# A change to a kernel

A Trainium2 kernel in raw Bass. Each change is traced through the code before it is run; then its result is given, and at the end why.

## The inputs

The reference program's inputs, by name, type and shape:

~~~text
x: float32 [6250, 128]
src: int32 [206250]
dst: int32 [206250]
edge_type_9: int32 [206250]
L0_gnn_W_msg: float32 [128, 128]
L0_gnn_b_msg: float32 [128]
L0_gnn_edge_embed: float32 [9, 128]
L0_gnn_W_ih: float32 [384, 128]
L0_gnn_W_hh: float32 [384, 128]
L0_gnn_b_ih: float32 [384]
L0_gnn_b_hh: float32 [384]
L1_gnn_fc_weight: float32 [128, 128]
L1_gnn_attn: float32 [1, 1, 128]
L1_gnn_eps: float32 [1]
~~~

## The kernel

This version passes the check below. Parts that the changes do not touch are left out, as marked.

~~~python
from contextlib import ExitStack, contextmanager
import concourse.bass as bass
from concourse import mybir
F32 = mybir.dt.float32
F16 = mybir.dt.float16
BF16 = mybir.dt.bfloat16
I32 = mybir.dt.int32
ALU = mybir.AluOpType
ACT = mybir.ActivationFunctionType
AX = mybir.AxisListType
RMAX = bass.bass_isa.ReduceOp.max
P = 128
CHUNK = 7
NC = 4
GROUP = CHUNK * NC
STEP = 4
NS = GROUP // STEP
# ... lines 18 to 20 left out
NODES = P
QUAD = 4
W = 6
CG = P // W
ROWS = CG * W
GB = ROWS // CG
BATCH = 7
RING = 2 * BATCH
CB = 3
GATHERED = 22
# ... lines 31 to 33 left out
def graph_layers(nc, x, src, dst, edge_type, W_msg, b_msg, edge_embed, W_ih, W_hh, b_ih, b_hh,
                 fc_weight, attn, eps, out):
    N, D = x.shape
    E = src.shape[0]
    NT = edge_embed.shape[0]
# ... lines 39 to 43 left out
    NTL = NQ * QUAD
    SPANS = -(-N // P)
    NPAD = NTL * NODES
# ... lines 47 to 49 left out
    BESIDE = GATHERED - 1
    CT = GC * GROUP
    CGN = CT // CG
    NBK = -(-CT // ROWS)
    CTX = NBK * P
    LO = P - NT
    HI = -(-N // LO)
    HW = HI * W
    PW = 3 * D + NT
    XROW = PW + 1
    WIDE = max(NPAD, NTL * D, HI * ROWS, 4 * CTX)
    assert CT == CGN * CG and CGN % 2 == 0 and BESIDE + 2 < CGN // 2 and (2 * CG) % RING == 0 and (2 * CG) % CB == 0
    assert N + P <= NPAD + 1 and HW <= 512 and PW <= 512 and NBK <= 16 and 3 * CTX <= NTL * D
    assert N * 2203 < 2 ** 24 and all(n * 2203 >> 18 == n // LO for n in range(N))
    rows = nc.dram_tensor("rows", [NPAD, 2 * D], F32).ap()
    parts = nc.dram_tensor("parts", [NPAD, 3 * D], BF16).ap()
    first_of = nc.dram_tensor("first_of", [1, P * KW], I32).ap()
    column_of = nc.dram_tensor("column_of", [1, P * KW], I32).ap()
    first_row = nc.dram_tensor("first_row", [1, P * KW], F32).ap()
# ... lines 69 to 74 stand in the diff
    with ExitStack() as whole:
        def sb(name, shape, dt, ctx=whole):
            return ctx.enter_context(nc.sbuf_tensor(name, shape, dt))
        def psum(name, shape, dt, ctx):
            return ctx.enter_context(nc.psum_tensor(name, shape, dt))
        def sem(name):
            return whole.enter_context(nc.semaphore(name))
        nodes = sb("nodes", [NODES, NTL, D], F32)
        work = sb("work", [P, WIDE], F32)
        sums = sb("sums", [P, max(NPAD, 4 * CTX)], F32)
        small_rows = sb("small_rows", [P, max(NPAD, HI * D)], F32)
        counts = small_rows[0:NT, :]
# ... lines 87 to 91 left out
        ident = sb("ident", [P, P], F32)
        ident_b = sb("ident_b", [P, P], BF16)
        wT = sb("wT", [P, 8, D], F32)
        table = sb("table", [NT, D], F32)
# ... lines 96 to 99 left out
        c_x = sb("c_x", [NODES, 1], F32)
        ones = sb("ones", [P, 1], F32)
        rdeg = sb("rdeg", [NODES, NTL], F32)
        stats = sb("stats", [NODES, QUAD, 6], F32)
        moments = sb("moments", [NODES, NTL, 2], F32)
        rstd = sb("rstd", [NODES, NTL], F32)
# ... lines 106 to 111 stand in the diff
            with eng.Fori(0, bodies) as k:
                yield k
        def node_of(eng, k):
            return eng.value_load(first_of[:, bass.ds(k, 1)], min_val=0, max_val=N - 1)
        def column(eng, k):
            return eng.value_load(column_of[:, bass.ds(k, 1)], min_val=0, max_val=TILES - GROUP)
# ... lines 118 to 120 left out
        x_parts = sb("x_parts", [P, HI, XROW], BF16, layer0)
        tab = sb("tab", [P, 3, max(NBK * ROWS, CT + CG)], F16, layer0)
        column_no = sb("column_no", [P, NBK, GB], F32, layer0)
        base_i = sb("base_i", [1, NBK, GB], I32, layer0)
        with ExitStack() as ph:
# ... lines 126 to 164 left out
            unit = sb("unit", [P, NG], F32, ph)
# ... lines 166 to 205 left out
            lo_cut = sem("lo_cut")
# ... lines 207 to 218 left out
            xf, xr = N // LO, N % LO
# ... lines 220 to 222 left out
            with nc.Block() as block:
                @block.sync
                def _(sp):
# ... lines 226 to 240 left out
                    if xr:
                        sp.dma_start(stage[0:xr, xf, :], x[xf * LO:N, :]).then_inc(stage_in[1], 16)
                    sp.wait_ge(pads_done, 3)
                    for tab_i, edges in ((dst_i, dst), (src_i, src), (type_i, edge_type)):
# ... lines 245 to 248 left out
                        at = full * P * GROUP
# ... lines 250 to 253 left out
                        if rl:
                            sp.dma_start(tab_i[rp:rp + 1, full * GROUP:full * GROUP + rl],
                                         edges[at + rp * GROUP:E].rearrange("(p j) -> p j", p=1)
# ... lines 257 to 263 left out
                    sp.dma_start(dst_left[CT:TILES, :].rearrange("t e -> (t e)").rearrange("(g p j) -> p g j", p=P,
                                                                                       j=GROUP),
                                 dst_t[:, CT:TILES].rearrange("p (g j) -> p g j", j=GROUP)).then_inc(left_out, 16)
                    sp.dma_start(dst_rows, dst_t[:]).then_inc(dst_out, 16)
# ... lines 268 to 273 stand in the diff
                    sp.wait_ge(left_out, 16 * (2 + (br > 0)))
                    sp.wait_ge(dst_out, 48)
                    sp.wait_ge(tables_out, 48)
                @block.gpsimd
                def _(pool):
# ... lines 279 to 282 left out
                    pool.memset(ident[:], 0.0).then_inc(zeroed, 1)
# ... lines 284 to 288 left out
                    pool.affine_select(out=head_of[:], in_=head_of[:], compare_op=ALU.not_equal, fill=1.0, base=0,
                                       pattern=[[-CG, GB], [0, CG]], channel_multiplier=1).then_inc(heads_done, 1)
# ... lines 291 to 304 left out
                def _(act):
# ... lines 306 to 327 left out
                    def cut_high(i):
                        b0, b1 = half_b[i]
                        act.wait_ge(stage_in[i], 16 * (1 + (i == 1 and xr > 0)))
                        act.copy(x_parts[0:LO, b0:b1, 0:D], stage[0:LO, b0:b1, :]).then_inc(hi_cut, 1)
                    def cut_mid(i):
                        b0, b1 = half_b[i]
                        act.wait_ge(rest_cut, i + 1)
                        act.copy(x_parts[0:LO, b0:b1, D:2 * D], stage[0:LO, b0:b1, :]).then_inc(mid_cut, 1)
                    act.wait_ge(w_turned, 8)
                    act.copy(wT[:, 0:4, :], w_ps[:, 0:4, :]).then_inc(w_copied, 1)
                    act.copy(wT[:, 4:8, :], w_ps[:, 4:8, :]).then_inc(w_copied, 1)
# ... lines 339 to 347 left out
                def _(pe):
# ... lines 349 to 354 left out
                    for i in range(8):
                        pe.transpose(w_ps[:, i, :], raw[:, i, :], ident[:]).then_inc(w_turned, 1)
# ... lines 357 to 366 left out
                    for g in range(GB):
                        mm = pe.matmul(small_ps[0:ROWS, 256 + g * NBK:256 + (g + 1) * NBK],
                                       spread_of[0:ROWS, g, :, :].rearrange("p t d -> p (t d)"),
                                       from_head[0:ROWS, :], start=True, stop=True)
                    mm.then_inc(head_summed, 1)
# ... lines 372 to 378 left out
                def _(dve):
# ... lines 380 to 400 left out
                    dve.scalar_tensor_tensor(out=row_f[:, 1:2], in0=row_i[:, 1:2], scalar=-float(W),
                                             in1=row_f[:, 0:1], op0=ALU.mult, op1=ALU.add).then_inc(coding, 1)
# ... lines 403 to 405 left out
                    dve.tensor_copy(x_parts[:, :, 3 * D:PW],
                                    ident[:, LO:P].unsqueeze(1).to_broadcast([P, HI, NT])).then_inc(parts_set, 1)
# ... lines 408 to 422 left out
                    dve.scalar_tensor_tensor(out=low_f, in0=high_i, scalar=-float(LO), in1=src_w,
                                             op0=ALU.mult, op1=ALU.add).then_inc(low_done, 1)
# ... lines 425 to 434 left out
                    dve.scalar_tensor_tensor(out=code_0, in0=high_i, scalar=float(W), in1=near,
                                             op0=ALU.mult, op1=ALU.add).then_inc(coding, 1)
# ... lines 437 to 460 left out
                    for i, (b0, b1) in enumerate(half_b):
                        dve.wait_ge(hi_cut, i + 1)
                        dve.tensor_tensor(stage[0:LO, b0:b1, :], stage[0:LO, b0:b1, :],
                                          x_parts[0:LO, b0:b1, 0:D], ALU.subtract).then_inc(rest_cut, 1)
# ... lines 465 to 479 left out
                    dve.tensor_tensor(far[:], far[:], dst_t[:, last], ALU.add).then_inc(prep, 1)
# ... lines 481 to 485 left out
                    for i, (b0, b1) in enumerate(half_b):
                        dve.wait_ge(mid_cut, i + 1)
                        dve.tensor_tensor(x_parts[0:LO, b0:b1, 2 * D:3 * D], stage[0:LO, b0:b1, :],
                                          x_parts[0:LO, b0:b1, D:2 * D], ALU.subtract).then_inc(lo_cut, 1)
# ... lines 490 to 495 left out
                    dve.tensor_tensor(span_f[:], ext_all[:, NG:2 * NG], ext_all[:, 0:NG], ALU.add).then_inc(prep, 1)
# ... lines 497 to 501 left out
                    dve.tensor_scalar(nwin[:], win_i[:], 1.0, None, ALU.add).then_inc(prep, 1)
                    dve.wait_ge(prep, 7)
                    dve.tensor_tensor_scan(upto[:], unit[:], nwin[:], 0.0, ALU.mult, ALU.add).then_inc(prep, 1)
# ... lines 505 to 522 left out
                    dve.tensor_reduce(of_k[:, 0, :], past[:], AX.X, ALU.add).then_inc(prep, 1)
# ... lines 524 to 528 left out
                    dve.tensor_reduce(of_k[:, 1, :], prod[:], AX.X, ALU.add).then_inc(prep, 1)
                    dve.wait_ge(prep, 15)
                    dve.tensor_reduce(of_k[:, 2, :], past[:], AX.X, ALU.add).then_inc(prep, 1)
                    dve.wait_ge(prep, 17)
                    dve.tensor_tensor(of_k[:, 2, :], k_f[:], of_k[:, 2, :], ALU.subtract).then_inc(prep, 1)
                    dve.tensor_scalar(of_k[:, 1, :], of_k[:, 1, :], low[:, 0:1], None, ALU.add).then_inc(prep, 1)
                    dve.wait_ge(prep, 19)
                    dve.scalar_tensor_tensor(out=first_k[:], in0=of_k[:, 2, :], scalar=float(P), in1=of_k[:, 1, :],
                                             op0=ALU.mult, op1=ALU.add).then_inc(prep, 1)
# ... lines 538 to 540 left out
                    dve.tensor_scalar(first_k[:], first_k[:], float(N - 1), None, ALU.min).then_inc(tables_done, 1)
# ... lines 542 to 544 left out
                    dve.scalar_tensor_tensor(out=first_k[:], in0=last_past[:], scalar=FAR, in1=first_k[:],
                                             op0=ALU.mult, op1=ALU.add).then_inc(tables_done, 1)
        with layer0 as ph:
            cols_sb = work[:, 0:HI * ROWS].bitcast(BF16).rearrange("p (u h c) -> p u h c", u=2, c=ROWS)
            left = sb("left", [P, RING, P], BF16, ph)
            right = sb("right", [P, RING, HW], BF16, ph)
            now = sb("now", [P, 2, 3, CG], F32, ph)
            turned_s = sb("turned_s", [P, 2, PW], F32, ph)
            place = sb("place", [P, 2, P], F32, ph)
# ... lines 554 to 570 stand in the diff
            now_done = sem("now_done")
            made = sem("made")
            counted = sem("counted")
            c_copied = sem("c_copied")
            applied = sem("applied")
            s_copied = sem("s_copied")
            place_done = sem("place_done")
# ... lines 578 to 583 stand in the diff
            body_taken = sem("body_taken")
            idx_in = [sem(f"idx_in0_{c}") for c in range(NC)]
# ... lines 586 to 601 stand in the diff
                trips = eng.value_load(trips_i[0:1, 0:1], min_val=1, max_val=2 * MAXB)
                with eng.Fori(0, trips) as k:
                    yield k
            @contextmanager
            def every_rest(eng):
                trips = eng.value_load(rest_i[0:1, 0:1], min_val=1, max_val=2 * MAXB)
                with eng.Fori(0, trips) as k:
                    yield k
# ... lines 610 to 621 stand in the diff
                    with every_left(sp) as k:
                        at_body = sp.snap(body, min_val=0, max_val=P * KW - 1)
                        col = column(sp, at_body)
                        sp.wait_ge(body_taken, k + 1)
                        sp.sem_inc(body_begun, 1)
                        sp.dma_start(dst_now[:], dst_left[bass.ds(col, GROUP), :].rearrange("t e -> (t e)")
                                     .rearrange("(p j) -> p j", j=GROUP)).then_inc(body_in, 16)
                        sp.dma_start(type_now[:], type_rows[:, bass.ds(col, GROUP)]).then_inc(body_in, 16)
                        sp.dma_start(first_now[:], first_row[:, bass.ds(at_body, 1)].to_broadcast([P, 1])
                                     ).then_inc(body_in, 16)
                        sp.dma_start(at_now[0:1, 0:1], first_of[:, bass.ds(at_body, 1)]).then_inc(body_in, 16)
                        for c in range(NC):
                            sp.wait_ge(summed, NC * k + c + 1)
                            sp.sem_inc(body_begun, 1)
                            sp.dma_start(idx[:, c, :], src_rows[:, bass.ds(col + c * CHUNK, CHUNK)]
                                         ).then_inc(idx_in[c], 16)
# ... lines 638 to 656 stand in the diff
                def _(dve):
                    def columns_of(g, h):
                        dve.tensor_copy(now[:, h, :, :], tab[:, :, bass.ds(CG * g, CG)]).then_inc(now_done, 1)
                    def add_group(g, at):
                        dve.wait_ge(posted, g + 3)
                        dve.wait_ge(added, 2 * g + 2)
                        dve.tensor_tensor(sums[:, bass.ds(at, P)], sums[:, bass.ds(at, P)], out_ps[:, 0:P], ALU.add
                                          ).then_inc(added, 1)
                        dve.tensor_tensor(counts[:, bass.ds(at, P)], counts[:, bass.ds(at, P)],
                                          out_ps[0:NT, P:2 * P], ALU.add).then_inc(added, 1)
                    def place_of(g, h):
                        dve.tensor_scalar(place[0:ROWS, h, :], iota_f[0:ROWS, :],
                                          column_no[0:ROWS, :, :].rearrange("p b g -> p (b g)")[:, bass.ds(g, 1)],
                                          None, ALU.is_equal).then_inc(place_done, 1)
                    def base_of(g):
                        return dve.value_load(base_i[:].rearrange("o b g -> o (b g)")[:, bass.ds(g, 1)],
                                              min_val=0, max_val=N - 1)
                    def begin_body(j, now_at):
                        dve.wait_ge(body_in, 64 * j + 64)
                        dve.wait_ge(hot_done, NC * j + 1)
                        dve.tensor_scalar(dl[:], dst_now[:], first_now[:], None, ALU.subtract).then_inc(dl_done, 1)
                        dve.sem_inc(body_begun, 1)
                        dve.reg_mov(now_at, dve.value_load(at_now[0:1, 0:1], min_val=0, max_val=N - 1))
                    def make_hot(j, c):
                        if c == 0:
# ... lines 682 to 688 stand in the diff
                            hot[:, c % 2, :, :],
                            iota_f[:].unsqueeze(1).to_broadcast([P, CHUNK, P]),
                            dl[:, c * CHUNK:(c + 1) * CHUNK].unsqueeze(2).to_broadcast([P, CHUNK, P]),
                            ALU.is_equal).then_inc(hot_done, 1)
                        if c == NC - 1:
# ... lines 694 to 706 stand in the diff
                    def make_pair(k, first, beside):
                        for h in range(2):
                            g = 2 * k + h
                            dve.wait_ge(now_done, g + 1)
                            if not (first and h == 0):
                                dve.sem_inc(at_begun, 1)
                            at = None if first else base_of(g - 2)
                            for t in range(CG):
                                n, s = 2 * CG * k + CG * h + t, (CG * h + t) % RING
                                if beside and CG * h + t == 0:
                                    begin_body(k - 1, body_at)
                                if beside and CG * h + t in HOT_AT:
# ... lines 719 to 733 left out
                                if t == 2 * BATCH - 1:
                                    if not (first and h == 0):
                                        dve.wait_ge(made, CG * g)
                                    columns_of(g + 1, 1 - h)
                            if not first:
                                add_group(g - 2, at)
                            if not (first and h == 0):
                                place_of(g - 1, 1 - h)
                    dve.sem_inc(added, 2)
# ... lines 743 to 749 stand in the diff
                    with dve.Fori(1, BESIDE + 1) as k:
                        make_pair(k, False, True)
                    with dve.Fori(BESIDE + 1, PAIRS) as k:
                        make_pair(k, False, False)
# ... lines 754 to 756 left out
                    add_body(BESIDE - 1, dve.snap(last_at, min_val=0, max_val=N - 1), CGN)
                    with every_rest(dve) as k:
                        j = k + BESIDE
                        begin_body(j, body_at)
                        for c in range(NC):
                            make_hot(j, c)
                        add_body(j, dve.snap(body_at, min_val=0, max_val=N - 1), CGN)
                @block.scalar
                def _(act):
                    def copy_sums(g, h):
# ... lines 767 to 787 stand in the diff
                                act.copy(cols_sb[:, h, :, t * W:(t + 1) * W],
                                         c_ps[:, (CG * h + t) % CB, 0:HW].rearrange("p (h d) -> p h d", d=W)
                                         ).then_inc(c_copied, 1)
                                if t == BLOCKS and not first:
# ... lines 792 to 798 stand in the diff
                        drain(k - 1)
                    with act.Fori(BESIDE + 1, PAIRS) as k:
                        copy_pair(k, False, False)
                    copy_sums(CGN - 2, 0)
# ... lines 803 to 810 stand in the diff
                    def apply(g, h, b0, b1):
                        for b in range(b0, b1):
                            mm = pe.matmul(span_ps[0:ROWS, h, 0:PW], cols_sb[:, h, b, :], x_parts[:, b, 0:PW],
                                           start=(b == 0), stop=(b == HI - 1))
                            if b == HI - 1:
                                mm.then_inc(applied, 1)
                    def ready(g):
                        pe.wait_ge(c_copied, CG * g + CG)
                        pe.wait_ge(s_copied, g + 1)
                    def post(g, h):
# ... lines 821 to 825 left out
                                      start=(i == 0), stop=(i == 2))
                        pe.matmul(out_ps[0:NT, P:2 * P], turned_s[0:ROWS, h, 3 * D:PW], place[0:ROWS, h, :],
                                  start=True, stop=True).then_inc(posted, 1)
                    def sum_tile(j, n):
# ... lines 830 to 844 stand in the diff
                            g = 2 * k + h
                            for t in range(CG):
                                n, s = 2 * CG * k + CG * h + t, (CG * h + t) % RING
                                pe.wait_ge(made, n + 1)
                                if not first or CG * h + t >= CB:
                                    pe.wait_ge(c_copied, n - CB + 1)
                                pe.matmul(c_ps[:, (CG * h + t) % CB, 0:HW], left[:, s, :], right[:, s, :],
                                          start=True, stop=True).then_inc(counted, 1)
                                if t >= BLOCKS and not (first and h == 0):
                                    if t == BLOCKS:
                                        ready(g - 1)
# ... lines 856 to 866 stand in the diff
                        count_pair(k, False, False)
                    ready(CGN - 1)
# ... lines 869 to 877 stand in the diff
            z_s = sb("z_s", [P, QN], F32, ph)
            n_s = sb("n_s", [P, QN], F32, ph)
            t_s = sb("t_s", [P, QN], F32, ph)
            d_s = sb("d_s", [P, QN], F32, ph)
            msg_ps = psum("msg_ps", [P, 512], F32, ph)
            r_ps = psum("r_ps", [P, 512], F32, ph)
            z_ps = psum("z_ps", [P, 512], F32, ph)
            i_ps = psum("i_ps", [P, 512], F32, ph)
            h_ps = psum("h_ps", [P, 512], F32, ph)
            xt_ps = psum("xt_ps", [P, 2, 512], F32, ph)
# ... lines 888 to 897 left out
            with nc.Block() as block:
# ... lines 899 to 924 left out
                def _(act):
                    act.sem_inc(xt_copied, 2)
                    for q in range(NQ):
                        act.wait_ge(xt_done, q + 1)
                        act.copy(work[:, q * QN:(q + 1) * QN], xt_ps[:, q % 2, 0:QN]).then_inc(xt_copied, 1)
                    act.sem_inc(msg_copied, 1)
                    act.sem_inc(z_done, 1)
                    with act.Fori(0, NQ) as q:
                        act.wait_ge(msg_done, q + 1)
                        act.wait_ge(gates, 3 * q + 3)
                        act.copy(msg[:], msg_ps[:, 0:QN]).then_inc(msg_copied, 1)
# ... lines 936 to 943 left out
                def _(dve):
                    dve.sem_inc(pre_done, 2)
                    dve.sem_inc(y_done, 4)
                    with dve.Fori(0, NQ) as q:
# ... lines 948 to 950 left out
                        dve.scalar_tensor_tensor(out=t_s[:], in0=h_ps[:, 0:QN], scalar=bhh[:, 2:3], in1=r_s[:],
                                                 op0=ALU.add, op1=ALU.mult).then_inc(pre_done, 1)
                        dve.wait_ge(pre_done, 2 * q + 3)
                        dve.tensor_tensor(t_s[:], t_s[:], i_ps[:, 0:QN], ALU.add).then_inc(pre_done, 1)
# ... lines 955 to 960 left out
                        dve.tensor_tensor(d_s[:], d_s[:], n_s[:], ALU.add).then_inc(y_done, 1)
                        dve.wait_ge(y_done, 4 * q + 7)
                        dve.tensor_tensor(work[:, cols], work[:, cols], d_s[:], ALU.add).then_inc(y_done, 1)
        with ExitStack() as ph:
# ... lines 965 to 971 left out
            with nc.Block() as block:
# ... lines 973 to 983 left out
                def _(act):
                    act.sem_inc(y_copied, 2)
                    for q in range(NQ):
                        act.wait_ge(y_turned, q + 1)
                        act.copy(nodes[:, q * QUAD:(q + 1) * QUAD, :], y_ps[:, q % 2, :, :]).then_inc(y_copied, 1)
# ... lines 989 to 991 left out
                def _(dve):
                    for q in range(NQ):
# ... lines 994 to 996 left out
                        for i in range(QUAD):
                            dve.bn_stats(stats[:, i, :], nodes[:, q * QUAD + i, :]).then_inc(stats_done, 1)
# ... lines 999 to 1002 left out
                    dve.tensor_scalar(rstd[:], moments[:, :, 1], LN_EPS, None, ALU.add).then_inc(spread, 1)
# ... lines 1004 to 1016 left out
        with ExitStack() as ph:
# ... lines 1018 to 1041 left out
            with nc.Block() as block:
# ... lines 1043 to 1067 left out
                def _(pe):
                    pe.sem_inc(p_done, 2)
                    for q in range(NQ):
# ... lines 1071 to 1086 left out
                        for i in range(QUAD):
                            mm = pe.matmul(p_ps[:, b, i, :], f_s[:, b, i * NODES:(i + 1) * NODES], wT[:, 1, :],
                                           start=True, stop=True)
                        mm.then_inc(p_done, 1)
                @block.scalar
                def _(act):
                    act.sem_inc(f_copied, 2)
                    act.sem_inc(p_copied, 2)
                    def copy_quad(h, b):
# ... lines 1096 to 1098 left out
                        act.copy(f_s[:, b, :], f_ps[:, b, 0:QN]).then_inc(f_copied, 1)
# ... lines 1100 to 1102 left out
                        act.copy(split[:, b, :, 0, :], p_ps[:, b, :, :]).then_inc(p_copied, 1)
# ... lines 1104 to 1115 left out
                def _(sp):
# ... lines 1117 to 1119 left out
                    def store_quad(h, b):
# ... lines 1121 to 1123 left out
                        sp.dma_start(rows_q[:, t, D:2 * D], nodes[:, t, :]).then_inc(feat_out, 16)
# ... lines 1125 to 1133 left out
        with ExitStack() as ph:
            got = sb("got1", [P, NS, STEP, 2 * D], F32, ph)
# ... lines 1136 to 1157 left out
            sum_ps = psum("sum_ps1", [P, 512], F32, ph)
# ... lines 1159 to 1166 left out
            hot_done = sem("hot_done1")
# ... lines 1168 to 1183 left out
            with nc.Block() as block:
                @block.sync
                def _(sp):
                    def load_first(k):
                        sp.dma_start(first_t[:], first_row[:, bass.ds(k, 1)].to_broadcast([P, 1])).then_inc(first_in, 16)
# ... lines 1189 to 1192 left out
                    def load_idx(c, col):
                        sp.dma_start(idx1[:, c, :], src_rows[:, bass.ds(col + c * STEP, STEP)]).then_inc(idx_in[c], 16)
# ... lines 1195 to 1205 left out
                    with every_body(sp) as k:
# ... lines 1207 to 1212 left out
                        sp.dma_start(dl_in[:], dst_rows[:, bass.ds(col, GROUP)]).then_inc(body_in, 16)
                        sp.dma_start(first_dl[:], first_row[:, bass.ds(k, 1)].to_broadcast([P, 1])).then_inc(body_in, 16)
                        sp.dma_start(at_now[0:1, 0:1], first_of[:, bass.ds(k, 1)]).then_inc(body_in, 16)
# ... lines 1216 to 1254 left out
                def _(dve):
                    def weigh(c, n):
                        dve.wait_ge(w_done, n + 2)
                        dve.wait_ge(summed, n + 1)
                        for i in range(STEP):
                            at = c * STEP + i
# ... lines 1261 to 1263 left out
                    def add_body(at, k):
                        dve.wait_ge(summed, NS * k + NS)
                        dve.tensor_tensor(sums[:, bass.ds(at, P)], sums[:, bass.ds(at, P)],
                                          sum_ps[:, 0:P], ALU.add).then_inc(added, 1)
                    dve.memset(got[:, NS - LATE:NS, :, D:2 * D], 0.0).then_inc(zeros_set, 1)
                    dve.memset(whot[:, NS - LATE:NS, :, :], 0.0).then_inc(zeros_set, 1)
                    dve.memset(sums[:, 0:NPAD], 0.0).then_inc(zeros_set, 1)
                    dve.memset(w_s[:, NS - 1, :], 0.0).then_inc(zeros_set, 1)
                    dve.memset(one1[:], 1.0).then_inc(zeros_set, 1)
                    dve.tensor_tensor_reduce(pr_s[:, 0, :], ident[:], iota_f[:], -1.0, 0.0,
                                             ALU.mult, ALU.add, pos[:]).then_inc(zeros_set, 1)
# ... lines 1275 to 1283 left out
                    with every_body(dve) as k:
                        for c in range(NS):
# ... lines 1286 to 1290 left out
                            for i in range(STEP):
                                mm = dve.tensor_tensor_reduce(pr_s[:, i, :], el[:, i, :], er[:, i, :], 1.0, 0.0,
                                                              ALU.mult, ALU.add, q_s[:, c, i:i + 1])
                            mm.then_inc(q_done, 1)
                            dve.wait_ge(q_done, n + 1)
                            dve.tensor_tensor(er, el, er, ALU.add).then_inc(s_done, 1)
# ... lines 1297 to 1308 left out
                            for i in range(STEP):
                                mm = dve.tensor_tensor_reduce(l_s[:, i, :], l_s[:, i, :], a_all[:], 1.0, 0.0,
                                                              ALU.mult, ALU.add, e_s[:, c, i:i + 1])
                            mm.then_inc(e_done, 1)
# ... lines 1313 to 1323 left out
                def _(act):
                    def match(c, k):
# ... lines 1326 to 1328 left out
                        act.wait_ge(hot_done, m + 1)
# ... lines 1330 to 1332 left out
                        act.activation(hot_t[:, c, :], apart1[:], ACT.Relu, scale=-1.0, bias=one1[:]
                                       ).then_inc(hot_done, 1)
# ... lines 1335 to 1338 left out
                    act.sem_inc(hot_done, 1)
# ... lines 1340 to 1342 left out
                    for c in range(TURN):
                        act.wait_ge(dst_in[c], 16)
                        act.wait_ge(less_done, 1)
                        act.wait_ge(hot_done, c + 1)
                        act.activation(apart1[:], dst_b[:, c, :], ACT.Abs, bias=less[:]).then_inc(apart_done, 1)
                        act.wait_ge(apart_done, c + 1)
                        act.activation(hot_t[:, c, :], apart1[:], ACT.Relu, scale=-1.0, bias=one1[:]
                                       ).then_inc(hot_done, 1)
# ... lines 1351 to 1364 left out
                def _(pe):
                    def expand(c, k):
# ... lines 1367 to 1369 left out
                        pe.wait_ge(hot_done, m + 2)
                        for i in range(STEP):
                            for part in range(3):
                                mm = pe.matmul(er_ps[:, c, i * D:(i + 1) * D], hot_t[:, c, i * P:(i + 1) * P],
                                               win[:, int(c >= HALF), part, :], start=(part == 0), stop=(part == 2))
                        mm.then_inc(er_done, 1)
                    def sum_rows(c, n):
                        pe.wait_ge(whot_done, n + 3)
                        for i in range(STEP):
                            mm = pe.matmul(sum_ps[:, 0:P], got[:, c, i, D:2 * D], whot[:, c, i, :],
                                           start=(c == 0 and i == 0), stop=(c == NS - 1 and i == STEP - 1))
                        mm.then_inc(summed, 1)
# ... lines 1382 to 1399 left out
        with ExitStack() as ph:
# ... lines 1401 to 1414 left out
            with nc.Block() as block:
# ... lines 1416 to 1429 left out
                def _(dve):
                    dve.sem_inc(steps, 1)
                    for q in range(NQ):
# ... lines 1433 to 1439 left out
                        dve.scalar_tensor_tensor(out=nodes[:, t, :], in0=nodes[:, t, :], scalar=c_x[:],
                                                 in1=mean_s[:], op0=ALU.mult, op1=ALU.add).then_inc(steps, 1)
                        dve.wait_ge(steps, S * q + 3)
                        for i in range(QUAD):
                            dve.bn_stats(stats[:, i, :], nodes[:, q * QUAD + i, :]).then_inc(steps, 1)
# ... lines 1445 to 1448 left out
                    dve.tensor_scalar(rstd[:], moments[:, :, 1], LN_EPS, None, ALU.add).then_inc(spread, 1)
# ... lines 1450 to 1459 left out
                def _(sp):
                    n = 0
                    starts = sorted(range(0, ft, 4), key=lambda t: t - (HERE if t >= HERE else 0))
                    for at in starts:
                        m = min(4, ft - at)
                        if at >= HERE:
                            sp.wait_ge(finished_pool, at - HERE + m)
                        else:
                            sp.wait_ge(finished, at + m)
                        sp.dma_start(out[at * NODES:(at + m) * NODES, :].rearrange("(t p) f -> p t f", p=NODES),
                                     nodes[:, at:at + m, :]).then_inc(stored, 16)
                        n += 1
                    if fr:
                        if ft >= HERE:
                            sp.wait_ge(finished_pool, ft - HERE + 1)
                        else:
                            sp.wait_ge(finished, ft + 1)
                        sp.dma_start(out[ft * NODES:N, :], nodes[0:fr, ft, :]).then_inc(stored, 16)
# ... lines 1478 to 1496 left out
~~~

## The check

Each version is built for the chip and then run in the instruction-level simulator with its race detector on. The run must end, and the outputs must be finite and agree with the reference within bounds. A version can fail by a data race, a semaphore race, a deadlock, NaN or inf, wrong values, a read of memory that it has not written, or a refusal by the build. The simulator fills memory that was never written with NaN and refuses most reads of bytes that still belong to an earlier tile.

## Change 1, to the kernel above

~~~diff
--- before.py
+++ after.py
@@ -69,6 +69,7 @@
     dst_rows = nc.dram_tensor("dst_rows", [P, TILES], F32).ap()
     NBT = -(-TILES // P)
     dst_row = nc.dram_tensor("dst_row", [1, NBT * P * P], F32).ap()
+    x_rows = nc.dram_tensor("x_rows", [N, 3 * D], BF16).ap()
     src_rows = nc.dram_tensor("src_rows", [P, TILES], I32).ap()
     type_rows = nc.dram_tensor("type_rows", [P, TILES], F16).ap()
     dst_left = nc.dram_tensor("dst_left", [TILES, P], F32).ap()
@@ -106,6 +107,7 @@
         dl = sb("dl", [P, GROUP], F32)
         idx = sb("idx", [P, NC, CHUNK], I32)
         chunk_begun = sem("chunk_begun")
+        x_out = sem("x_out")
         @contextmanager
         def every_body(eng):
             bodies = eng.value_load(bodies_i[0:1, 0:1], min_val=1, max_val=MAXB)
@@ -268,6 +270,11 @@
                     sp.dma_start(src_rows, src_i[:]).then_inc(dst_out, 16)
                     sp.wait_ge(kind_cut, 1)
                     sp.dma_start(type_rows, type_h[:]).then_inc(dst_out, 16)
+                    sp.wait_ge(lo_cut, 2)
+                    sp.dma_start(x_rows[0:xf * LO, :].rearrange("(b p) f -> p b f", p=LO),
+                                 x_parts[0:LO, 0:xf, 0:3 * D]).then_inc(x_out, 16)
+                    if xr:
+                        sp.dma_start(x_rows[xf * LO:N, :], x_parts[0:xr, xf, 0:3 * D]).then_inc(x_out, 16)
                     sp.wait_ge(tables_done, 3)
                     for to, table_k in ((first_of, first_ki), (column_of, column_ki), (first_row, first_k)):
                         sp.dma_start(to.rearrange("o (p w) -> (o p) w", w=KW), table_k[:]).then_inc(tables_out, 16)
@@ -554,17 +561,15 @@
             c_ps = psum("c_ps", [P, CB, 512], F32, ph)
             span_ps = psum("span_ps", [P, 2, 512], F32, ph)
             out_ps = psum("out_ps", [P, 512], F32, ph)
-            got = sb("got0", [P, NC, CHUNK, D], F32, ph)
-            hot = sb("hot0", [P, 2, CHUNK, P], F32, ph)
-            hot_b = sb("hot_b", [P, 2, CHUNK, P], BF16, ph)
-            kind = sb("kind", [P, 2, CHUNK, NT], BF16, ph)
+            got = sb("got0", [P, NC, CHUNK, XROW], BF16, ph)
+            hot = sb("hot0", [P, 2, CHUNK, P], BF16, ph)
+            body_s = sb("body_s", [P, PW], F32, ph)
             dst_now = sb("dst_now", [P, GROUP], F32, ph)
             type_now = sb("type_now", [P, GROUP], F16, ph)
             first_now = sb("first_now", [P, 1], F32, ph)
             at_now = sb("at_now", [P, 1], I32, ph)
-            acc_s = sb("acc_s", [P, 2, P], F32, ph)
             sum_ps = psum("sum_ps", [P, 512], F32, ph)
-            cnt_ps = psum("cnt_ps", [P, 512], F32, ph)
+            body_ps = psum("body_ps", [P, 512], F32, ph)
             zeroed0 = sem("zeroed0")
             nodes_set = sem("nodes_set")
             nodes_in = sem("nodes_in")
@@ -578,6 +583,7 @@
             posted = sem("posted")
             added = sem("added0")
             body_added = sem("body_added")
+            body_posted = sem("body_posted")
             at_begun = sem("at_begun")
             body_in = sem("body_in")
             body_begun = sem("body_begun")
@@ -586,16 +592,14 @@
             gathered = [sem(f"gathered0_{c}") for c in range(NC)]
             dl_done = sem("dl_done0")
             hot_done = sem("hot_done0")
-            hot_cast = sem("hot_cast")
             summed = sem("summed0")
             drained = sem("drained")
             ft, fr = N // NODES, N % NODES
             PAIRS = CGN // 2
             POST, BLOCKS = 5, 2
-            TILE_AT = {3 + 38 * n // GROUP: n for n in range(GROUP)}
+            TILE_AT = {5 + 36 * n // GROUP: n for n in range(GROUP)}
             HOT_AT = {1 + 10 * c: c for c in range(NC)}
-            CAST_AT = {10 * c: c for c in range(NC)}
-            ADD_AT = 2 * CG - RING
+            POST_AT, ADD_AT = 2, 2 * CG - RING
             assert max(TILE_AT) < 2 * CG and len(TILE_AT) == GROUP
             @contextmanager
             def every_left(eng):
@@ -610,12 +614,6 @@
             with nc.Block() as block:
                 @block.sync
                 def _(sp):
-                    sp.wait_ge(nodes_set, 1)
-                    if ft:
-                        sp.dma_start(nodes[:, 0:ft, :], x[0:ft * NODES, :].rearrange("(t p) f -> p t f", p=NODES)
-                                     ).then_inc(nodes_in, 16)
-                    if fr:
-                        sp.dma_start(nodes[0:fr, ft, :], x[ft * NODES:N, :]).then_inc(nodes_in, 16)
                     body, bodies, tmp = (sp.alloc_register(f"{name}_left") for name in ("body", "bodies", "tmp"))
                     sp.reg_mov(body, sp.value_load(skip_i[0:1, 0:1], min_val=1, max_val=MAXB))
                     sp.reg_mov(bodies, sp.value_load(bodies_i[0:1, 0:1], min_val=1, max_val=MAXB))
@@ -638,19 +636,26 @@
                         sp.reg_alu(body, body, 1, op=ALU.add)
                         sp.reg_alu(tmp, body, bodies, op=ALU.is_lt)
                         sp.reg_alu(body, body, tmp, op=ALU.mult)
+                    sp.wait_ge(nodes_set, 1)
+                    if ft:
+                        sp.dma_start(nodes[:, 0:ft, :], x[0:ft * NODES, :].rearrange("(t p) f -> p t f", p=NODES)
+                                     ).then_inc(nodes_in, 16)
+                    if fr:
+                        sp.dma_start(nodes[0:fr, ft, :], x[ft * NODES:N, :]).then_inc(nodes_in, 16)
                     sp.wait_ge(nodes_in, 16 * ((ft > 0) + (fr > 0)))
                 @block.gpsimd
                 def _(pool):
                     pool.memset(nodes[:, ft:NTL, :], 0.0).then_inc(nodes_set, 1)
                     pool.memset(sums[:, 0:NPAD], 0.0).then_inc(zeroed0, 1)
                     pool.memset(counts[:, 0:NPAD], 0.0).then_inc(zeroed0, 1)
+                    pool.wait_ge(x_out, 16 * (1 + (xr > 0)))
                     with every_left(pool) as k:
                         for c in range(NC):
                             pool.wait_ge(idx_in[c], 16 * k + 16)
                             pool.sem_inc(chunk_begun, 1)
                             for i in range(CHUNK):
                                 pool.indirect_dma_start(
-                                    got[:, c, i, :], None, x,
+                                    got[:, c, i, 0:3 * D], None, x_rows,
                                     bass.IndirectOffsetOnAxis(ap=idx[:, c, i:i + 1], axis=0)
                                 ).then_inc(gathered[c], 16)
                 @block.vector
@@ -682,7 +687,7 @@
                             dve.wait_ge(dl_done, j + 1)
                         dve.wait_ge(summed, NC * j + c + NC - 1)
                         dve.tensor_tensor(
-                            kind[:, c % 2, :, :],
+                            got[:, c, :, 3 * D:PW],
                             type_now[:, c * CHUNK:(c + 1) * CHUNK].unsqueeze(2).to_broadcast([P, CHUNK, NT]),
                             iota_f[:, 0:NT].unsqueeze(1).to_broadcast([P, CHUNK, NT]), ALU.is_equal)
                         dve.tensor_tensor(
@@ -694,13 +699,13 @@
                             dve.wait_ge(hot_done, NC * j + NC + 1)
                             dve.sem_inc(body_taken, 1)
                     def add_body(j, at, groups):
-                        dve.wait_ge(drained, j + 2)
+                        dve.wait_ge(body_posted, j + 3)
                         dve.wait_ge(added, 2 * groups + 2)
                         dve.wait_ge(body_added, 2 * j + 4)
-                        dve.tensor_tensor(sums[:, bass.ds(at, P)], sums[:, bass.ds(at, P)], acc_s[:, 0, :], ALU.add
+                        dve.tensor_tensor(sums[:, bass.ds(at, P)], sums[:, bass.ds(at, P)], body_ps[:, 0:P], ALU.add
                                           ).then_inc(body_added, 1)
-                        dve.tensor_tensor(counts[:, bass.ds(at, P)], counts[:, bass.ds(at, P)], acc_s[0:NT, 1, :],
-                                          ALU.add).then_inc(body_added, 1)
+                        dve.tensor_tensor(counts[:, bass.ds(at, P)], counts[:, bass.ds(at, P)],
+                                          body_ps[0:NT, P:2 * P], ALU.add).then_inc(body_added, 1)
                     body_at, last_at = dve.alloc_register("body_at"), dve.alloc_register("last_at")
                     dve.reg_mov(body_at, 0)
                     dve.reg_mov(last_at, 0)
@@ -743,7 +748,7 @@
                     dve.sem_inc(body_added, 2)
                     dve.sem_inc(body_taken, 1)
                     dve.sem_inc(hot_done, 1)
-                    dve.memset(acc_s[:], 0.0).then_inc(zeroed0, 1)
+                    dve.memset(body_s[:], 0.0).then_inc(zeroed0, 1)
                     columns_of(0, 0)
                     make_pair(0, True, False)
                     dve.wait_ge(zeroed0, 3)
@@ -767,21 +772,15 @@
                         act.wait_ge(applied, g + 1)
                         act.wait_ge(posted, g + 1)
                         act.copy(turned_s[0:ROWS, h, :], span_ps[0:ROWS, h, 0:PW]).then_inc(s_copied, 1)
-                    def cast_hot(j, c):
-                        act.wait_ge(hot_done, NC * j + c + 2)
-                        act.copy(hot_b[:, c % 2, :, :], hot[:, c % 2, :, :]).then_inc(hot_cast, 1)
                     def drain(j):
                         act.wait_ge(summed, NC * j + NC + NC)
-                        act.wait_ge(body_added, 2 * j + 4)
-                        act.copy(acc_s[:, 0, :], sum_ps[:, 0:P])
-                        act.copy(acc_s[0:NT, 1, :], cnt_ps[0:NT, 0:P]).then_inc(drained, 1)
+                        act.wait_ge(body_posted, j + 2)
+                        act.copy(body_s[:], sum_ps[:, 0:PW]).then_inc(drained, 1)
                     def copy_pair(k, first, beside):
                         for h in range(2):
                             g = 2 * k + h
                             for t in range(CG):
                                 n = 2 * CG * k + CG * h + t
-                                if beside and CG * h + t in CAST_AT:
-                                    cast_hot(k - 1, CAST_AT[CG * h + t])
                                 act.wait_ge(counted, n + 1)
                                 if t == 0 and not first:
                                     act.wait_ge(applied, g - 1)
@@ -792,7 +791,6 @@
                                     copy_sums(g - 2, h)
                     act.sem_inc(s_copied, 2)
                     act.sem_inc(drained, 1)
-                    act.sem_inc(hot_cast, 1)
                     copy_pair(0, True, False)
                     with act.Fori(1, BESIDE + 1) as k:
                         copy_pair(k, False, True)
@@ -803,8 +801,6 @@
                     copy_sums(CGN - 1, 1)
                     with every_rest(act) as k:
                         j = k + BESIDE
-                        for c in range(NC):
-                            cast_hot(j, c)
                         drain(j)
                 @block.tensor
                 def _(pe):
@@ -830,15 +826,21 @@
                         c, i = n // CHUNK, n % CHUNK
                         if i == 0:
                             pe.wait_ge(gathered[c], 16 * CHUNK * j + 16 * CHUNK)
-                            pe.wait_ge(hot_cast, NC * j + c + 2)
+                            pe.wait_ge(hot_done, NC * j + c + 2)
                         if n == 0:
                             pe.wait_ge(drained, j + 1)
-                        pe.matmul(cnt_ps[0:NT, 0:P], kind[:, c % 2, i, :], hot_b[:, c % 2, i, :],
-                                  start=(n == 0), stop=(n == GROUP - 1))
-                        mm = pe.matmul(sum_ps[:, 0:P], got[:, c, i, :], hot[:, c % 2, i, :],
+                        mm = pe.matmul(sum_ps[:, 0:PW], hot[:, c % 2, i, :], got[:, c, i, 0:PW],
                                        start=(n == 0), stop=(n == GROUP - 1))
                         if i == CHUNK - 1:
                             mm.then_inc(summed, 1)
+                    def post_body(j):
+                        pe.wait_ge(drained, j + 2)
+                        pe.wait_ge(body_added, 2 * j + 4)
+                        for i in range(3):
+                            pe.matmul(body_ps[:, 0:P], body_s[:, i * D:(i + 1) * D], ident[:],
+                                      start=(i == 0), stop=(i == 2))
+                        pe.matmul(body_ps[0:NT, P:2 * P], body_s[:, 3 * D:PW], ident[:],
+                                  start=True, stop=True).then_inc(body_posted, 1)
                     def count_pair(k, first, beside):
                         steps = CG - BLOCKS
                         for h in range(2):
@@ -856,11 +858,15 @@
                                     apply(g - 1, 1 - h, HI * (t - BLOCKS) // steps, HI * (t - BLOCKS + 1) // steps)
                                 if t == POST and not first:
                                     post(g - 2, h)
+                                if beside and CG * h + t == POST_AT:
+                                    post_body(k - 2)
                                 if beside and CG * h + t in TILE_AT:
                                     sum_tile(k - 1, TILE_AT[CG * h + t])
                     pe.sem_inc(posted, 2)
                     pe.sem_inc(summed, NC)
+                    pe.sem_inc(body_posted, 1)
                     count_pair(0, True, False)
+                    pe.wait_ge(zeroed0, 3)
                     with pe.Fori(1, BESIDE + 1) as k:
                         count_pair(k, False, True)
                     with pe.Fori(BESIDE + 1, PAIRS) as k:
@@ -869,9 +875,11 @@
                     apply(CGN - 1, 1, 0, HI)
                     post(CGN - 2, 0)
                     post(CGN - 1, 1)
+                    post_body(BESIDE - 1)
                     with every_rest(pe) as k:
                         for n in range(GROUP):
                             sum_tile(k + BESIDE, n)
+                        post_body(k + BESIDE)
         with ExitStack() as ph:
             msg = sb("msg", [P, QN], F32, ph)
             r_s = sb("r_s", [P, QN], F32, ph)
~~~

### Trace

1. The diff in order.
   - New DRAM `x_rows` [N, 3D] BF16 and semaphore `x_out`.
   - First block, SP: waits `lo_cut` 2, then stores `x_parts[..., 0:3D]` to `x_rows` in one or two DMAs.
   - Layer-0 buffers: `got` becomes [P, 4, 7, XROW] BF16 and `hot` becomes BF16. `hot_b`, `kind` and `acc_s` go and `body_s` [P, PW] F32 arrives. Bank `cnt_ps` becomes `body_ps`; semaphore `hot_cast` goes and `body_posted` arrives.
   - `TILE_AT` becomes 5+36n//28; `CAST_AT` goes; `POST_AT`=2 is new.
   - SP loads `nodes` after its loop; Pool waits `x_out` and gathers from `x_rows`.
   - DVE writes one-hot types into `got[:, c, :, 3D:PW]`, and `add_body` reads `body_ps`.
   - ACT: casts removed, and `drain` copies `sum_ps[:, 0:PW]` to `body_s`.
   - PE: one matmul per tile, new `post_body`, and a wait for `zeroed0` 3.

2. Is `x_parts` complete when SP reads it? The low cut of half i waits `mid_cut` i+1, the middle cut waits `rest_cut` i+1, and the rest waits `hi_cut` i+1. Both low cuts increment `lo_cut`, and 2 is its total, so columns 0:3D of both halves are written. Columns 3D:PW, written under `parts_set`, are not read here. The stage loads on SP are issued before this wait, and the cuts do not depend on the later table stores, so the printed lines show no cycle.

3. Does `x_rows` have every row before a gather? The first DMA covers 0:xf*LO and the second xf*LO:N, partition p of block b being row b*LO+p on both sides. Pool waits `16 * (1 + (xr > 0))`, the full total of `x_out`. The Trainium skill's DMA page says only a full count proves that the data landed, and this is the full count. `x_parts` belongs to `layer0`, so it outlives the DMAs, and Pool's wait falls before its release.

4. Shapes. The assertion with 2203 >> 18 fits LO = 119, so NT = 9, PW = 393 and XROW = 394 if D = 128. The output `sum_ps[:, 0:393]` is 1572 bytes, inside a 2 KiB bank. `hot` is stationary [128, 128] and `got` moving [128, 393], both bf16, accumulating in fp32. The gather fills 384 elements per row from rows of 384. DVE fills columns 384..392; column 393 is neither written nor read. Starts are multiples of 2 bytes, as the SBUF page requires.

5. Space. Old: 14336 + 7168 + 3584 + 252 + 1024 = 26364 bytes. New: 22064 + 3584 + 1572 = 27220. Growth is 856 bytes; the overall total cannot be formed from the printed lines. PSUM: 3 + 2 + 1 + 1 + 1 = 8 banks, as before.

6. Can DVE overwrite `got[:, c, :, 3D:PW]` while PE still reads it? `make_hot(j, c)` waits `summed >= 4j+c+3`. The initial 4 leave 4j+c-1 real chunks finished, the last of index 4j+c-2. The former user of this slot is chunk 4(j-1)+c = 4j+c-4, which is done. `hot[:, c % 2]` was last used by 4j+c-2, also done. The gather touches other bytes of the row, and its slot is freed by SP's `summed >= 4k+c+1`, then `idx_in`, then Pool's wait. Both directions hold.

7. Does PE see the one-hots? `hot_done` starts at 1, and chunk (j,c) brings it to 4j+c+2, which is PE's new wait. The write into `got` carries no increment, but it stands before the `hot` write on DVE, whose queue is strict FIFO according to the skill. The later instruction's completion carries the earlier one.

8. `body_posted` counting. The initial value is 1, and posts start at j = -1 (k = 1), so post j brings it to j+3. `add_body(j)` waits j+3. `drain(j)` waits j+2, meaning post j-1 has finished reading `body_s`. At k=1 `post_body(-1)` waits `drained >= 1` and `body_added >= 2`, both initial. It reads `body_s`, set by the DVE memset, and PE waits `zeroed0` 3 = two Pool memsets plus this one. It posts zeros, so an add for j = -1 at address 0 adds nothing.

9. Middle trip, k = 10. PE at step 2 waits `drained >= 10`: ACT's `drain(8)` at the end of pair 9 gives 1+9 = 10. It waits `body_added >= 20`. With the call for k-2 left out but implied by the tail's `add_body(BESIDE - 1, ...)`, pairs 1..9 give 2+18 = 20. `drain(8)` needs `summed` 40 (tiles of body 8, PE pair 9) and `body_posted >= 10` (post 7, PE pair 9). Every requirement lies in an earlier pair.

10. Could DVE deadlock against the new tile positions? Chunk 0 ends at n=6, step 5+7 = 12; chunk 1 at n=13, step 21. `make_hot` for c=2 runs at DVE step 21 and needs PE step 12; c=3 runs at 31 and needs step 21. PE's first tiles of chunks 0..3 are at steps 5, 14, 23 and 32, with hots at DVE steps 1, 11, 21 and 31. Operands for steps 12 and 21 lie in batches of 7 that end at 13 and 27, before steps 21 and 31. The last tile is at 5+34 = 39, below 42, and the step is above one, so all 28 are distinct. No cycle appears; the bodies of lines 719 to 733 are left out.

11. `body_ps` reuse. `post_body(j)` waits `body_added >= 2j+4`, the value after both adds of j-1, so PE never writes the bank under a DVE read. The second group's `start=True` clears the bank's bits in its quadrant, but the PSUM page says data stays and the first group has stopped. The values survive.

12. Values. `body_s[:, iD:(i+1)D].T @ ident` is [feature, node], and three parts sum to x; the last is [type, node]. Both match the former orientation of `sums` and `counts`.

13. Last trips. After k=21, `drained` = 22 and `body_added` = 44. `post_body(20)` needs 22 and 44 and gives `body_posted` 23, which `add_body(20)` awaits. In the rest loop j=21: `drain` needs 23, post needs `drained` 23 and `body_added` 46, and add needs 24. Each is produced in turn.

14. `hot_cast` and its waits are all gone. `sum_ps` is restarted only after `drained >= j+1`. The moved `nodes` load still waits `nodes_set`, its completion is awaited at SP's end, and no printed line in this block reads `nodes`.

15. Weighing: no fault was found. The riskiest access is PE's write to `body_ps` against DVE's adds, closed by `pe.wait_ge(body_added, 2 * j + 4)`; next is DVE's write into `got`, closed by the `summed` wait. What remains uncertain is total SBUF space and the unprinted lines of `make_pair`. The forecast is a pass.

Verdict before the run: it passes the check (chance of passing: 87 in 100).

### Result

The version passed the check. It also gave the right result on a Trainium2 chip.

## Why change 1 passed

A near version failed with a data race:

~~~text
RaceCondition: Single-core race (core 0)
WRITE(got0) without proper synchronization with prior op WRITE(got0) that updates gathered0_0 to 32, but this WRITE only waited on gathered0_0 >= 0. The prior op is SDMA packets on SWDGE queue 0 (qPoolDynamic) engines 0,1,2,3,4,5,6,7,8,9,10,11,12,13,14,15 (#1 on engine 0).
The two writes touch different bytes of one aligned 4-byte SBUF block, which the hardware read-modify-writes as a unit.
[cut]
~~~

From that version to this one:

~~~diff
--- before.py
+++ after.py
@@ -562,5 +562,5 @@
             span_ps = psum("span_ps", [P, 2, 512], F32, ph)
             out_ps = psum("out_ps", [P, 512], F32, ph)
-            got = sb("got0", [P, NC, CHUNK, PW], BF16, ph)
+            got = sb("got0", [P, NC, CHUNK, XROW], BF16, ph)
             hot = sb("hot0", [P, 2, CHUNK, P], BF16, ph)
             body_s = sb("body_s", [P, PW], F32, ph)
@@ -830,5 +830,5 @@
                         if n == 0:
                             pe.wait_ge(drained, j + 1)
-                        mm = pe.matmul(sum_ps[:, 0:PW], hot[:, c % 2, i, :], got[:, c, i, :],
+                        mm = pe.matmul(sum_ps[:, 0:PW], hot[:, c % 2, i, :], got[:, c, i, 0:PW],
                                        start=(n == 0), stop=(n == GROUP - 1))
                         if i == CHUNK - 1:
~~~

The version holds because the gather and the DVE type write never share an aligned 4-byte block of `got`. That rule comes from the message.

With D = 128 and NT = 9, `PW` is 393. The near version's row was 393 bf16 elements, or 786 bytes. Row 0's last type column covers bytes 784 and 785, and row 1 starts at 786, so both fall in block 784 to 787. The gather of row 1 in chunk 0 takes `gathered0_0` to 32, the value in the message. The other write, likely the DVE `tensor_tensor` into `got[:, c, :, 3 * D:PW]`, waits on no `gathered`.

`got = sb("got0", [P, NC, CHUNK, XROW], BF16, ph)` makes the row 394 elements, or 788 bytes, a multiple of 4. The gather then covers bytes 0 to 767 of a row and the DVE write 768 to 785. Bytes 786 and 787 are padding, so neither write shares a block with the other, within a row or across rows. The matmul reads `got[:, c, i, 0:PW]`, which leaves the unwritten pad column out.

The gather and the type write are still unordered. Disjoint blocks protect them, and PE waits for both through `gathered[c]` and `hot_done`.

The trace in hindsight. The outcome was right, but the place that nearly breaks was not closed.

Step 6 rests on "The gather touches other bytes of the row". That is true, yet disjoint bytes were not enough for the near version. Step 4 came closest: it noted that column 393 is "neither written nor read" and stopped at 2-byte starts, without finding the 788-byte pitch. Step 15 ranked `body_ps` first and closed `got` by the `summed` wait, which orders DVE against PE and not against the gather.

The counts of steps 8, 9, 10 and 13 recount correctly. The pass settles the SBUF total doubted in steps 5 and 15. It also clears, in the simulator, the left-out `make_pair` lines on which steps 9 and 10 leaned; the chip's right result is a separate observation.

To carry over. When a DMA and a compute engine fill neighbouring 2-byte columns of one SBUF tile with no order between them, compute the row pitch and the column boundary in bytes, and check that no aligned 4-byte block holds bytes of both, across row ends too.
